# A change to a kernel

A Trainium2 kernel in raw Bass. Each change is traced through the code before it is run; then its result is given, and at the end why.

## The inputs

From the reference program:

~~~python
kernel_name = 'mk_xattn_ffn_d2_seqx_r8_6004d9'
~~~

The reference program's inputs, by name, type and shape:

~~~text
x: float32 [8, 256, 128]
ctx_1024: float32 [8, 256, 128]
mask_BxSxS2_ik1: int32 [8, 256, 256]
mask_BxS2_bf1: bool [8, 256]
L0_xattn_w_q: float32 [128, 128]
L0_xattn_w_k: float32 [128, 128]
L0_xattn_w_v: float32 [128, 128]
L0_xattn_w_o: float32 [128, 128]
L0_ffn_gate_weight: float32 [32, 128]
L0_ffn_e_score_correction_bias: float32 [32]
L0_ffn_experts_gate_up: float32 [32, 128, 128]
L0_ffn_experts_down: float32 [32, 128, 64]
L0_ffn_shared_gate_w: float32 [128, 128]
L0_ffn_shared_up_w: float32 [128, 128]
L0_ffn_shared_down_w: float32 [128, 128]
L1_xattn_ln_x_g: float32 [128]
L1_xattn_ln_x_b: float32 [128]
L1_xattn_ln_l_g: float32 [128]
L1_xattn_ln_l_b: float32 [128]
L1_xattn_qn_g: float32 [64]
L1_xattn_kn_g: float32 [64]
L1_xattn_Wq: float32 [128, 1024]
L1_xattn_Wkv: float32 [128, 2048]
L1_xattn_Wout: float32 [1024, 128]
L1_xattn_bout: float32 [128]
L1_ffn_router_w: float32 [8, 128]
L1_ffn_W1: float32 [8, 128, 512]
L1_ffn_b1: float32 [8, 512]
L1_ffn_W2: float32 [8, 512, 128]
L1_ffn_b2: float32 [8, 128]
~~~

## The kernel

This version passes the check below. Parts that the changes do not touch are left out, as marked.

~~~python
from contextlib import ExitStack
import numpy as np
import concourse.bass as bass
from concourse import mybir
F32 = mybir.dt.float32
F16 = mybir.dt.float16
BF16 = mybir.dt.bfloat16
I32 = mybir.dt.int32
U32 = mybir.dt.uint32
U8 = mybir.dt.uint8
ALU = mybir.AluOpType
ACT = mybir.ActivationFunctionType
AX = mybir.AxisListType
ds = bass.ds
P = 128
D = 128
B = 8
S = 256
T = B * S
NT = T // P
QT = S // P
# ... lines 22 to 29 left out
        self.engine, self.sem, self.base, self.steps = engine, sem, 0, 0
# ... lines 31 to 63 left out
def project_layer0(nc, io, keep):
    with ExitStack() as ctx:
# ... lines 66 to 91 left out
        jobs = [("k", g) for g in range(4)] + [("v", g) for g in range(4)]
        jobs += [(kind, g) for g in range(4) for kind in ("t", "q")]
        order = {job: n for n, job in enumerate(jobs)}
        split = [n for n, job in enumerate(jobs) if job[0] != "v"]
# ... lines 96 to 99 left out
        def _(sp):
# ... lines 101 to 108 left out
            for i, name in enumerate(("k", "q")):
                sp.wait_ge(hi_done, order[(name, 3)] + 1)
                sp.wait_ge(lo_done, lows(order[(name, 3)]))
                at = 2 if name == "k" else 0
                sp.dma_start(io["parts"].rearrange("a p t -> p a t")[:, at:at + 2, :],
                             parts[:, at:at + 2, :]).then_inc(stored, 16)
# ... lines 115 to 125 left out
        def _(act):
            layer_norm_all_act(act, centred, squared, var_done, root_done, nrm, squares, small, 1)
            for n, (kind, g) in enumerate(jobs):
                act.wait_ge(bank_ready, n + 1)
                if kind == "v":
                    act.copy(v_all[:, 4 * g:4 * g + 4, :], banks[n % 4][:].rearrange("p (t d) -> p t d", t=4)).then_inc(hi_done, 1)
                    continue
                out = x_hi if kind == "t" else parts[:, 0 if kind == "q" else 2, :]
                act.copy(out[:, 512 * g:512 * g + 512], banks[n % 4][:]).then_inc(hi_done, 1)
        @block.tensor
        def _(pe):
# ... lines 137 to 140 left out
            for n, (kind, g) in enumerate(jobs):
# ... lines 142 to 164 left out
        def _(dve):
# ... lines 166 to 181 left out
            for n, (kind, g) in enumerate(jobs):
# ... lines 183 to 188 left out
def attend_layer0(nc, io, keep):
    with ExitStack() as ctx:
# ... lines 191 to 198 left out
        nothing = keep["nothing"]
# ... lines 200 to 203 left out
        probs = [sb(f"b_probs{i}", [P, QT, 2, S], F32) for i in range(2)]
# ... lines 205 to 207 left out
        summed = sb("b_summed", [P, S], F32)
        inverse = sb("b_inverse", [P, S], F32)
        mixed = sb("b_mixed", [P, S], F32)
# ... lines 211 to 213 left out
        mix = psum("b_mix", [P, 512])
# ... lines 215 to 219 left out
        scored, exp_done, weighed, mix_taken = (sem(n) for n in (
            "scored", "exp_done", "weighed", "mix_taken"))
        inverted, att_done, out_ready, added = sem("inverted"), sem("att_done"), sem("out_ready"), sem("added")
        block = ctx.enter_context(nc.Block())
        def wide(buf, kt, g):
            at = (kt * 2 + g) * 8 * P
            return v_wide[buf][:, at:at + 8 * (P + K0)].rearrange("p (h s) -> p h s", s=P + K0)[:, :, 0:K0]
        @block.sync
        def _(sp):
            def load(b, par):
                if not (isinstance(b, int) and b < 2):
# ... lines 231 to 233 left out
                for stack, rows in ((q_stack[par], (q_hi, q_hi, q_lo)), (k_stack[par], (k_hi, k_lo, k_hi))):
                    for i, part in enumerate(rows):
# ... lines 236 to 252 left out
        def _(pool):
# ... lines 254 to 256 left out
            def place_values(b, par):
                for kt in range(QT):
                    for g in range(2):
                        values = v_all[:, ds(QT * b + kt, 1), 64 * g:64 * g + 64].rearrange("p t (h j) -> p (t h) j", j=K0)
                        ins = nc.gpsimd.tensor_tensor(wide(par, kt, g), values, bc(nothing[:], (P, 8, K0), 2), ALU.add)
# ... lines 262 to 270 left out
        def _(pe):
            def row_scores_of(b, par, p):
                for qt in range(QT):
                    first = isinstance(b, int) and b == 0 and p == 0
# ... lines 275 to 282 left out
            def turn_max(b):
                pe.wait_ge(neg_done, b + 1)
                if not (isinstance(b, int) and b < 2):
                    pe.wait_ge(added, b - 1)
                pe.transpose(misc[0:QT * H0, 0:P], neg_max[:], ident32[:]).then_inc(turned, 1)
            def scores_of(b, par, p):
                if not (isinstance(b, int) and b == 0 and p < 2):
                    pe.wait_ge(exp_done, b * NP0 + p - 1)
                for kt in range(QT):
                    for i in range(2):
                        pe.matmul(scores[p % 2][:, kt, i, :], k_stack[par][:, 2 * p + i, P * kt:P * kt + P],
                                  q_stack[par][:, 2 * p + i, :], start=(i == 0), stop=False, skip_group_check=True)
                    mm = pe.matmul(scores[p % 2][:, kt], ident16[:], bias_k[:, ds(QT * b + kt, 1), :].to_broadcast((P, 2, S)),
                                   start=False, stop=True, skip_group_check=True)
                mm.then_inc(scored, 1)
            def weigh(b, par, p):
                pe.wait_ge(exp_done, b * NP0 + p + 1)
                g = p // 4
                if p % 4 == 0 and not (isinstance(b, int) and b == 0 and g == 0):
                    pe.wait_ge(mix_taken, 2 * b + g)
                for i in range(2):
                    for kt in range(QT):
                        at = ((kt * 2 + g) * 8 + (2 * p + i) % 8) * P
                        mm = pe.matmul(mix[:, 0:S], v_wide[par][:, at:at + P], probs[p % 2][:, kt, i, :],
                                       start=(p % 4 == 0 and i == 0 and kt == 0), stop=(p % 4 == 3 and i == 1 and kt == 1))
# ... lines 308 to 346 left out
        def _(act):
            def take_mix(b, g):
                act.wait_ge(weighed, NP0 * b + 4 * g + 4)
                if not (isinstance(b, int) and b == 0):
                    act.wait_ge(att_done, b)
                act.copy(summed[64 * g:64 * g + 64, :], mix[64:128, 0:S])
                act.copy(mixed[64 * g:64 * g + 64, :], mix[0:64, 0:S]).then_inc(mix_taken, 1)
            def take_rows(b):
                act.wait_ge(turned, b + 1)
                if not (isinstance(b, int) and b == 0):
                    act.wait_ge(max_in, 16 * QT * b)
                act.copy(neg_rows[:], misc[0:QT * H0, 0:P]).then_inc(rows_done, 1)
            def step(b, ahead=True):
                for p in range(NP0):
                    act.wait_ge(scored, b * NP0 + p + 1)
                    if not (isinstance(b, int) and b == 0 and p < 2):
                        act.wait_ge(weighed, b * NP0 + p - 1)
                    act.activation(probs[p % 2][:], scores[p % 2][:], ACT.Exp, scale=K0 ** -0.5).then_inc(exp_done, 1)
# ... lines 365 to 378 left out
        def _(dve):
# ... lines 380 to 382 left out
            for par in range(2):
                for kt in range(QT):
                    for g in range(2):
                        at = (kt * 2 + g) * 8 * P + 64
                        ones = v_wide[par][:, at:at + 8 * (P + K0)].rearrange("p (h s) -> p h s", s=P + K0)
# ... lines 388 to 392 left out
            def maxima(b, par, p):
                for qt in range(QT):
                    dve.wait_ge(rows_ready, b * 2 * NP0 + 2 * p + qt + 1)
                    if p == 0 and qt == 0 and not (isinstance(b, int) and b == 0):
# ... lines 397 to 399 left out
            def negate(b):
                dve.wait_ge(max_done, (b + 1) * 2 * NP0)
                if not (isinstance(b, int) and b == 0):
# ... lines 403 to 405 left out
            def normalise(b):
                dve.wait_ge(mix_taken, 2 * (b + 1))
                dve.reciprocal(inverse[:], summed[:]).then_inc(inverted, 1)
                dve.wait_ge(inverted, b + 1)
                if not (isinstance(b, int) and b == 0):
                    dve.wait_ge(out_ready, b)
                dve.tensor_tensor(attended[:], mixed[:], inverse[:], ALU.mult).then_inc(att_done, 1)
            def add(b):
                dve.wait_ge(out_ready, b + 1)
                rows = xr[:, ds(QT * b, QT), :]
                dve.tensor_tensor(rows, misc[:, 0:S].rearrange("p (t d) -> p t d", t=QT), rows,
# ... lines 417 to 448 left out
def experts_layer0(nc, io, keep):
    with ExitStack() as ctx:
# ... lines 451 to 457 left out
        nothing = keep["nothing"]
# ... lines 459 to 520 left out
        def _(pool):
            def split(j, k, par):
                pool.wait_ge(w_in[par], 16 * (j + 1))
                if not (isinstance(k, int) and k < 2):
# ... lines 525 to 535 left out
        def _(pe):
# ... lines 537 to 551 left out
            def down(k, par, c):
                n = NCH * k + c
                pe.wait_ge(hidden_done, n + 1)
                first = isinstance(k, int) and k == 0
                last = isinstance(k, int) and k == PAIRS
                pe.matmul(acc[:, CH * c:CH * c + CH], w[par][:, 2, :], hidden[c % 2][:], start=first, stop=last).then_inc(down_done, 1)
            def chunk(k, par, c, routed=True):
                n = NCH * k + c
                cols = slice(CH * c, CH * c + CH)
                first = isinstance(k, int) and k == 0 and c == 0
# ... lines 562 to 570 left out
            def pair(j, k, par, routed=True):
                pe.wait_ge(w_lo_done, k + 1)
                for c in range(NCH):
# ... lines 574 to 576 left out
                    elif not (isinstance(k, int) and k == 0):
# ... lines 578 to 600 left out
        def _(act):
            layer_norm_all_act(act, centred, squared, var_done, root_done, nrm, squares, small, 1)
            for g in range(4):
                act.wait_ge(turned, g + 1)
                act.copy(x_hi[:, CH * g:CH * g + CH], ring[g][:]).then_inc(hi_done, 1)
            act.wait_ge(logits_done, 1)
            act.activation(score[:].rearrange("p t e -> p (t e)"), misc[:], ACT.Sigmoid).then_inc(scored, 1)
            def silus(k):
                for c in range(NCH):
                    n = NCH * k + c
                    act.wait_ge(gate_ready, n + 1)
                    if not (isinstance(k, int) and k == 0 and c < 2):
# ... lines 613 to 618 left out
            for g in range(4):
                act.copy(y_t[:, CH * g:CH * g + CH], acc[:, CH * g:CH * g + CH]).then_inc(y_taken, 1)
        @block.vector
        def _(dve):
# ... lines 623 to 633 left out
            def hiddens(k, routed=True):
                for c in range(NCH):
# ... lines 636 to 640 left out
                    if not (isinstance(k, int) and k == 0 and c < 2):
# ... lines 642 to 688 left out
            for g in range(4):
                dve.wait_ge(y_turned, g + 1)
                rows = xr[:, 4 * g:4 * g + 4, :]
                dve.tensor_tensor(rows, ring[g][:].rearrange("p (t d) -> p t d", t=4), rows, ALU.add).then_inc(y_added, 1)
H1 = 16
D1 = 64
HU = H1 // 2
PU = HU // 2
NK1 = 2 * S
KT = NK1 // P
MROW1 = D1
def prepare_layer1(nc, io, keep):
    with ExitStack() as ctx:
# ... lines 702 to 712 left out
        wq, wkv = sb("wq", [P, H1 * D1], F32), sb("wkv", [P, 2 * H1 * D1], F32)
        norm_w = sb("norm_w", [P, 4], F32)
        q_gain, k_gain = sb("q_gain", [P, D1], F32), sb("k_gain", [P, D1], F32)
# ... lines 716 to 736 left out
            sp.wait_ge(mask_done, 1)
            sp.dma_start(io["mask_bias"], mask_bias[:]).then_inc(mask_out, 16)
            sp.wait_ge(mask_out, 16)
        @block.gpsimd
        def _(pool):
            pool.wait_ge(mask_in, 16)
            nc.gpsimd.tensor_scalar(mask_bias[:], mask8[:], 0.0, MASKED, ALU.is_equal, ALU.mult).then_inc(mask_done, 1)
            pool.wait_ge(w_hi_done, 1)
            nc.gpsimd.tensor_tensor(wq_lo[:], wq[:], wq_hi[:], ALU.subtract).then_inc(mask_done, 1)
            pool.wait_ge(w_hi_done, 2)
            nc.gpsimd.tensor_tensor(wkv_lo[:], wkv[:], wkv_hi[:], ALU.subtract).then_inc(mask_done, 1)
            pool.wait_ge(mask_done, 3)
        @block.scalar
        def _(act):
            layer_norm_all_act(act, centred, squared, var_done, root_done, ctx_nrm, squares, small, 1)
            act.wait_ge(wq_in, 16)
            act.copy(wq_hi[:], wq[:]).then_inc(w_hi_done, 1)
            act.wait_ge(wkv_in, 16)
            act.copy(wkv_hi[:], wkv[:]).then_inc(w_hi_done, 1)
            layer_norm_all_act(act, centred, squared, var_done, root_done, nrm, squares, small, 2)
            layer_norm_all_act(act, centred, squared, var_done, root_done, lat_nrm, squares, small, 3)
            for n in range(8):
                hi = keep["ctx_hi"] if n < 4 else keep["lat_hi"]
                act.wait_ge(bank_taken, n + 1)
                act.copy(hi[:, 512 * (n % 4):512 * (n % 4) + 512], turned[n % 2][:]).then_inc(hi_done, 1)
        @block.tensor
        def _(pe):
            for n in range(8):
                pe.wait_ge(ctx_done if n < 4 else lat_done, 1)
                if n >= 4:
                    pe.wait_ge(bank_taken, n - 3)
                rows = ctx_nrm if n < 4 else lat_nrm
                for i in range(4):
                    mm = pe.transpose(banks[n % 4][:, P * i:P * i + P], rows[:, 4 * (n % 4) + i, :], ident32[:])
                mm.then_inc(bank_ready, 1)
        @block.vector
        def _(dve):
            chain = Chain(dve, steps)
            dve.wait_ge(ctx_in, 16)
            inv = layer_norm_all(dve, chain, centred, squared, var_done, root_done, ctx_rows, ctx_nrm, squares, small, 1)
            dve.tensor_tensor(ctx_nrm[:], ctx_nrm[:], bc(inv, (P, NT, D), 2), ALU.mult).then_inc(ctx_done, 1)
            inv = layer_norm_all(dve, chain, centred, squared, var_done, root_done, xr, nrm, squares, small, 2)
            chain.then(dve.tensor_tensor(nrm[:], nrm[:], bc(inv, (P, NT, D), 2), ALU.mult))
            dve.wait_ge(small_in, 64)
            chain.then(dve.tensor_tensor(xr[:], xr[:], bc(bout[:], (P, NT, D), 1), ALU.add))
            inv = layer_norm_all(dve, chain, centred, squared, var_done, root_done, nrm, lat_nrm, squares, small, 3)
            dve.tensor_tensor(lat_nrm[:], lat_nrm[:], bc(inv, (P, NT, D), 2), ALU.mult).then_inc(lat_done, 1)
            chain.then(dve.tensor_tensor(keep["qk_gain"][:], q_gain[:], k_gain[:], ALU.mult))
            chain.then(dve.tensor_scalar(keep["qk_gain"][:], keep["qk_gain"][:], D1 ** -0.5, None, ALU.mult))
            def take(n):
                at = 0 if n < 4 else 2
                dve.wait_ge(bank_ready, n + 1)
                if n >= 2:
                    dve.wait_ge(hi_done, n - 1)
                    dve.wait_ge(lo_done, n - 1)
                dve.tensor_scalar(turned[n % 2][:], banks[n % 4][:], norm_w[:, at:at + 1], norm_w[:, at + 1:at + 2],
                                  ALU.mult, ALU.add).then_inc(bank_taken, 1)
            def low(n):
                hi, lo = (keep["ctx_hi"], keep["ctx_lo"]) if n < 4 else (keep["lat_hi"], keep["lat_lo"])
                cols = slice(512 * (n % 4), 512 * (n % 4) + 512)
                dve.wait_ge(hi_done, n + 1)
                dve.tensor_tensor(lo[:, cols], turned[n % 2][:], hi[:, cols], ALU.subtract).then_inc(lo_done, 1)
            take(0)
            for n in range(8):
                if n < 7:
                    take(n + 1)
                low(n)
def plan_step(s, first, last):
    p = s % PU
    prepare = not (last and s >= PU)
    ahead = not (last and s == 2 * PU - 1)
    rows = [("r", i, qt) for i in range(2) for qt in range(QT)] + [("neg",)] if ahead else []
    before = [] if first and s == 0 else [("w", -1, kt) for kt in range(KT)]
    jobs = []
    if prepare:
        jobs = [[("k", t) for t in range(KT)] + [("q", t) for t in range(QT)],
                [("v", t) for t in range(KT)],
                [("tk", t) for t in range(KT)] + [("tq", t) for t in range(QT)],
                []][p]
    if s == 1 and not first:
        jobs = [("o",)] + jobs
    head = [("s", 0, 0), ("s", 0, 1)]
    tail = [("s", 1, 0), ("s", 1, 1)] + [("w", 0, kt) for kt in range(KT)]
    atoms = head + before + rows + tail if p == PU - 1 else rows + head + before + tail
    out, done = [], 0
    for n, atom in enumerate(atoms):
        out.append(atom)
        due = min(len(jobs), (n + 1) * (len(jobs) + 1) // len(atoms))
        while done < due:
            out.append(jobs[done])
            done += 1
    out += jobs[done:]
    if prepare and p == 1:
        at = out.index(("s", 0, 1)) + 1
        out[at:at] = [("root",)]
        out += [("split", j) for j in range(4)]
    if prepare and p == 2:
        at = out.index(("neg",)) + 1
        out[at:at] = [("split", j) for j in range(4, 6)]
    if ahead:
        out.append(("m",))
    return out
MISC = ("k", "q", "v", "tk", "tq", "o", "m")
START = [("k", t) for t in range(KT)] + [("q", t) for t in range(QT)] + [("root",)] + [("v", t) for t in range(KT)] \
    + [("split", j) for j in range(6)] + [("tk", t) for t in range(KT)] + [("tq", t) for t in range(QT)] \
    + [("r", i, qt) for i in range(2) for qt in range(QT)] + [("neg",), ("m",)]
def misc_uses(events):
    return sum(1 for e in events if e[0] in MISC)
class Batch:
    STEPS = 2 * PU
    def __init__(self, b, first=False, last=False):
        self.b, self.first, self.last = b, first, last
        whole = sum(misc_uses(plan_step(s, False, False)) for s in range(self.STEPS))
        self.misc = misc_uses(START) if first else misc_uses(START) - 1 + whole * b
    def steps(self):
        use = self.misc
        for s in range(self.STEPS):
            events = []
            for e in plan_step(s, self.first, self.last):
                events.append((e, use))
                if e[0] in MISC:
                    use = use + 1
            yield s, events
def attend_layer1(nc, io, keep):
    with ExitStack() as ctx:
        def sb(name, shape, dt):
            return ctx.enter_context(nc.sbuf_tensor("e_" + name, shape, dt))
        def psum(name, shape):
            return ctx.enter_context(nc.psum_tensor("e_" + name, shape, F32))
        def sem(name):
            return ctx.enter_context(nc.semaphore("e_" + name))
        xr, ident32, ident16 = keep["xr"], keep["ident32"], keep["ident16"]
        q_stack = [sb(f"q_stack{i}", [P, HU, S], F16) for i in range(2)]
        k_stack = [sb(f"k_stack{i}", [P, HU, NK1], F16) for i in range(2)]
        q_high = [sb(f"q_high{i}", [P, HU, S], F16) for i in range(2)]
        k_high = [sb(f"k_high{i}", [P, HU, NK1], F16) for i in range(2)]
        v_ones = [sb(f"v_ones{i}", [P, KT, HU, P], F32) for i in range(2)]
        raw = sb("raw", [P, 6, HU, D1], F32)
        squares = [sb(f"squares{i}", [P, HU, D1], F32) for i in range(2)]
        sum_sq = sb("sum_sq", [P, 6 * HU], F32)
        inv = sb("inv", [P, 6 * HU], F32)
        natural = sb("natural", [P, 6, HU, P], F16)
        probs = [sb(f"probs{i}", [P, KT, S], F32) for i in range(2)]
        row_max = sb("row_max", [P, 2, QT], F32)
        neg_max = sb("neg_max", [P, 2 * QT], F32)
        neg_rows = [sb(f"neg_rows{i}", [2 * QT, P], F16) for i in range(2)]
        mixed = sb("mixed", [P, S], F32)
        summed = sb("summed", [P, S], F32)
        inverse = sb("inverse", [P, S], F32)
        attended = sb("attended", [P, H1 // 2, S], F32)
        row_scores = [psum(f"row_scores{i}", [P, NK1]) for i in range(QT)]
        scores = [psum(f"scores{i}", [P, KT, S]) for i in range(2)]
        mix = psum("mix", [P, 512])
        misc = psum("misc", [P, 512])
        cleared, fixed = sem("cleared"), sem("fixed")
        misc_ready, misc_taken = sem("misc_ready"), sem("misc_taken")
        squared, summed_sq, root_done, inv_steps, inv_done, normed, gained, hi_done, lo_done = (sem(n) for n in (
            "squared", "summed_sq", "root_done", "inv_steps", "inv_done", "normed", "gained", "hi_done", "lo_done"))
        copied = [sem(f"copied{i}") for i in range(2)]
        rows_ready, max_done, neg_done, max_in = (sem(n) for n in ("rows_ready", "max_done", "neg_done", "max_in"))
        scored, exp_done, weighed, mix_taken, inverted, att_done = (sem(n) for n in (
            "scored", "exp_done", "weighed", "mix_taken", "inverted", "att_done"))
        COPIES = 5
        UB = 2
        block = ctx.enter_context(nc.Block())
        def flow(engine, program):
            program(Batch(0, first=True))
            with engine.Fori(1, B - 1) as b:
                program(Batch(b))
            program(Batch(B - 1, last=True))
        @block.sync
        def _(sp):
            def finish(b, par, unit):
                if not (isinstance(unit, int) and unit < 2):
                    sp.wait_ge(scored, HU * (unit - 1))
                sp.dma_start(k_high[par][0:D1, :, :], k_stack[par][0:D1, :, :]).then_inc(copied[par], 16)
                sp.dma_start(q_high[par][0:D1, :, :], q_stack[par][D1:P, :, :]).then_inc(copied[par], 16)
# ... lines 914 to 918 left out
            def place_max(q, par, p, rows):
                sp.dma_start(q_high[par][MROW1:MROW1 + 1, 2 * p:2 * p + 2, :].rearrange("o h (t c) -> o (h t) c", t=QT), neg_rows[rows][:]).then_inc(max_in, 16)
# ... lines 921 to 927 left out
            def batch(bt):
                for s, events in bt.steps():
                    b, hf, p = bt.b, s // PU, s % PU
                    for (name, *rest), use in events:
# ... lines 932 to 934 left out
                        if name == "m":
                            sp.wait_ge(misc_taken, use + 1)
                            q = 2 * PU * b + s + 1
                            place_max(q, hf if p < PU - 1 else 1 - hf, (p + 1) % PU, (s + 1) % 2)
            flow(sp, batch)
        @block.gpsimd
        def _(pool):
# ... lines 942 to 944 left out
            def unit(u):
                def norm(j):
                    pool.wait_ge(inv_done, u + 1)
                    nc.gpsimd.tensor_tensor(raw[:, j], raw[:, j], bc(inv[:, HU * j:HU * j + HU], (P, HU, D1), 2),
                                            ALU.mult).then_inc(normed, 1)
                def low(j):
                    at = slice(D1, P) if j < KT else slice(0, D1)
                    hi = slice(0, D1) if j < KT else slice(D1, P)
                    pool.wait_ge(hi_done, 6 * u + j + 1)
                    nc.gpsimd.tensor_tensor(natural[:, j, :, at], raw[:, j], natural[:, j, :, hi],
# ... lines 955 to 963 left out
        def _(pe):
# ... lines 965 to 968 left out
            def shared(event, use, b, hf):
                name, *rest = event
                if not (isinstance(use, int) and use == 0):
                    pe.wait_ge(misc_taken, use)
                if name in ("k", "v", "q"):
                    t = rest[0]
                    of_ctx = name != "q" and t < QT
                    hi, lo = (keep["ctx_hi"], keep["ctx_lo"]) if of_ctx else (keep["lat_hi"], keep["lat_lo"])
                    at = ds(S * b + P * (t % QT), P)
                    w = ("wq_hi", "wq_lo") if name == "q" else ("wkv_hi", "wkv_lo")
                    col = (H1 * D1 if name == "v" else 0) + HU * D1 * hf
                    cols = slice(col, col + HU * D1)
                    three(misc[:], hi[:, at], lo[:, at], keep[w[0]][:, cols], keep[w[1]][:, cols]).then_inc(misc_ready, 1)
            def turn(j, use, u):
                pe.wait_ge(misc_taken, use)
                pe.wait_ge(lo_done, 6 * u + j + 1)
                for h in range(HU):
                    mm = pe.transpose(misc[:].bitcast(F16)[:, P * h:P * h + P], natural[:, j, h, :], ident16[:])
                mm.then_inc(misc_ready, 1)
            def turn_max(use, q):
                pe.wait_ge(misc_taken, use)
                pe.wait_ge(neg_done, q + 1)
                pe.transpose(misc[0:2 * QT, 0:P], neg_max[:], ident32[:]).then_inc(misc_ready, 1)
            def rows(q, par, p, i, qt):
                if not (isinstance(q, int) and q == 0 and i == 0):
                    pe.wait_ge(max_done, 4 * q + 2 * i + qt - 1)
                h = 2 * p + i
                pe.matmul(row_scores[qt][:], q_high[par][:, h, P * qt:P * qt + P], k_high[par][:, h, :],
                          start=True, stop=True).then_inc(rows_ready, 1)
            pe.wait_ge(keep["wout_in"], 16)
            use = 0
            for e in START:
                if e[0] in ("k", "q", "v"):
                    shared(e, use, 0, 0)
                elif e[0] in ("tk", "tq"):
                    turn(e[1] + (KT if e[0] == "tq" else 0), use, 0)
                elif e[0] == "r":
                    if e[1:] == (0, 0):
                        pe.wait_ge(copied[0], 16 * COPIES)
                        pe.wait_ge(fixed, 32)
                        pe.wait_ge(cleared, 8)
                    rows(0, 0, 0, *e[1:])
                elif e[0] == "m":
                    turn_max(use, 0)
                use += e[0] in MISC
            def batch(bt):
                b = bt.b
                for s, events in bt.steps():
                    hf, p = s // PU, s % PU
                    q = 2 * PU * b + s
                    for event, use in events:
                        name, *rest = event
                        if name in ("k", "q", "v"):
                            shared(event, use, b + hf, 1 - hf)
                        elif name in ("tk", "tq"):
                            turn(rest[0] + (KT if name == "tq" else 0), use, UB * b + hf + 1)
                        elif name == "m":
                            turn_max(use, q + 1)
                        elif name == "o":
                            pe.wait_ge(misc_taken, use)
                            project(b)
                        elif name == "r":
                            par = hf if p < PU - 1 else 1 - hf
                            if p == PU - 1 and tuple(rest) == (0, 0):
                                pe.wait_ge(copied[par], 16 * COPIES * (b + 1 if par else b + 2))
                            rows(q + 1, par, (p + 1) % PU, *rest)
                        elif name == "s":
                            i, half = rest
                            g, h = 2 * q + i, 2 * p + i
                            if i == 0 and half == 0:
                                pe.wait_ge(max_in, 16 * (q + 1))
                            if half == 0 and not (bt.first and s == 0):
                                pe.wait_ge(exp_done, g - 1)
                            for kt in (2 * half, 2 * half + 1):
                                out = scores[i][:, kt, :]
                                cols = slice(P * kt, P * kt + P)
                                pe.matmul(out, k_stack[hf][:, h, cols], q_stack[hf][:, h, :], start=True, stop=False)
                                mm = pe.matmul(out, k_high[hf][:, h, cols], q_high[hf][:, h, :], start=False, stop=True)
                            if half:
                                mm.then_inc(scored, 1)
                        elif name == "w":
                            weigh(2 * q + rest[0], (hf if rest[0] == 0 or p else 1 - hf), (2 * p + rest[0]) % HU, rest[0] % 2, rest[1])
            def weigh(g, par, h, buf, kt):
                if kt == 0:
                    pe.wait_ge(exp_done, g + 1)
                    if not (isinstance(g, int) and g == 0):
                        pe.wait_ge(mix_taken, g)
                mm = pe.matmul(mix[:, 0:S], v_ones[par][:, kt, h, :], probs[buf][:, kt, :], start=(kt == 0), stop=(kt == KT - 1))
                if kt == KT - 1:
                    mm.then_inc(weighed, 1)
            def project(b):
                pe.wait_ge(att_done, H1 // 2 * b)
                for qt in range(QT):
                    for pair in range(H1 // 2):
                        mm = pe.matmul(misc[:, P * qt:P * qt + P], attended[:, pair, P * qt:P * qt + P], keep["wout"][:, pair, :],
                                       start=(pair == 0), stop=(pair == H1 // 2 - 1))
                mm.then_inc(misc_ready, 1)
            flow(pe, batch)
            for kt in range(KT):
                weigh(H1 * B - 1, 1, HU - 1, 1, kt)
            pe.wait_ge(misc_taken, FINAL_USE)
            project(B)
        @block.scalar
        def _(act):
            def shared(event, use, par, u):
                name, *rest = event
                act.wait_ge(misc_ready, use + 1)
                if name in ("k", "q"):
                    j = rest[0] + (KT if name == "q" else 0)
                    if not (isinstance(u, int) and u == 0):
                        act.wait_ge(lo_done, 6 * u)
                    act.copy(raw[:, j], misc[:].rearrange("p (h d) -> p h d", h=HU)).then_inc(misc_taken, 1)
                    act.wait_ge(misc_taken, use + 1)
                    if not (isinstance(u, int) and u == 0 and j < 2):
                        act.wait_ge(summed_sq, 6 * u + j - 1)
                    act.activation(squares[j % 2][:], raw[:, j], ACT.Square).then_inc(squared, 1)
                elif name == "v":
                    act.copy(v_ones[par][:, rest[0], :, 0:D1], misc[:].rearrange("p (h d) -> p h d", h=HU)).then_inc(misc_taken, 1)
                elif name in ("tk", "tq"):
                    stack = k_stack[par] if name == "tk" else q_stack[par]
                    act.copy(stack[:, :, P * rest[0]:P * rest[0] + P],
                             misc[:].bitcast(F16).rearrange("p (h t) -> p h t", h=HU)).then_inc(misc_taken, 1)
            def take_rows(use, q, buf):
                act.wait_ge(misc_ready, use + 1)
                if not (isinstance(q, int) and q < 2):
                    act.wait_ge(max_in, 16 * (q - 1))
                act.copy(neg_rows[buf][:], misc[0:2 * QT, 0:P]).then_inc(misc_taken, 1)
            def roots(u):
                act.wait_ge(summed_sq, 6 * (u + 1))
                act.activation(sum_sq[:], sum_sq[:], ACT.Sqrt, scale=1.0 / D1).then_inc(root_done, 1)
            use = 0
            for e in START:
                if e[0] == "m":
                    take_rows(use, 0, 0)
                elif e[0] in MISC:
                    shared(e, use, 0, 0)
                elif e[0] == "root":
                    roots(0)
                use += e[0] in MISC
            def take_mix(q, g, i):
                act.wait_ge(weighed, g + 1)
                if i == 0 and not (isinstance(q, int) and q == 0):
                    act.wait_ge(att_done, q)
                at = slice(D1 * i, D1 * i + D1)
                act.copy(summed[at, :], mix[D1:P, 0:S])
                act.copy(mixed[at, :], mix[0:D1, 0:S]).then_inc(mix_taken, 1)
            def batch(bt):
                b = bt.b
                for s, events in bt.steps():
                    hf, p = s // PU, s % PU
                    q = 2 * PU * b + s
                    for event, use in events:
                        name, *rest = event
                        if name == "m":
                            take_rows(use, q + 1, (s + 1) % 2)
                        elif name == "o":
                            pass
                        elif name in MISC:
                            shared(event, use, 1 - hf, UB * b + hf + 1)
                        elif name == "root":
                            roots(UB * b + hf + 1)
                        elif name == "s" and rest[1] == 1:
                            g = 2 * q + rest[0]
                            act.wait_ge(scored, g + 1)
                            if not (bt.first and s == 0):
                                act.wait_ge(weighed, g - 1)
                            act.activation(probs[rest[0]][:], scores[rest[0]][:], ACT.Exp).then_inc(exp_done, 1)
                        elif name == "w" and rest[1] == KT - 1:
                            take_mix(q, 2 * q + rest[0], rest[0] % 2)
            flow(act, batch)
            take_mix(2 * PU * B - 1, H1 * B - 1, 1)
        @block.vector
        def _(dve):
            for par in range(2):
                dve.memset(v_ones[par][:, :, :, D1:P], 1.0).then_inc(cleared, 1)
            dve.wait_ge(cleared, 6)
            for par in range(2):
                dve.memset(k_high[par][MROW1:MROW1 + 1, :, :], 1.0).then_inc(cleared, 1)
            chain = Chain(dve, inv_steps)
            def sum_squares(u, j):
                dve.wait_ge(squared, 6 * u + j + 1)
                if j == 0 and not (isinstance(u, int) and u == 0):
                    dve.wait_ge(inv_done, u)
                dve.tensor_reduce(sum_sq[:, HU * j:HU * j + HU], squares[j % 2][:], AX.X, ALU.add).then_inc(summed_sq, 1)
            def invert(u):
                dve.wait_ge(root_done, u + 1)
                if not (isinstance(u, int) and u == 0):
                    dve.wait_ge(normed, 6 * u)
                chain.start(u)
                chain.then(dve.tensor_scalar(inv[:], sum_sq[:], 1e-8, None, ALU.max))
                dve.reciprocal(inv[:], inv[:]).then_inc(inv_done, 1)
            def high(u, j):
                dve.wait_ge(normed, 6 * u + j + 1)
                at = slice(0, D1) if j < KT else slice(D1, P)
                if j >= KT:
                    dve.tensor_tensor(raw[:, j], raw[:, j], bc(keep["qk_gain"][:], (P, HU, D1), 1), ALU.mult).then_inc(gained, 1)
                    dve.wait_ge(gained, QT * u + j - KT + 1)
                dve.tensor_copy(natural[:, j, :, at], raw[:, j]).then_inc(hi_done, 1)
            def maximum(q, i, qt):
                dve.wait_ge(rows_ready, 4 * q + 2 * i + qt + 1)
                if i == 0 and qt == 0 and not (isinstance(q, int) and q == 0):
                    dve.wait_ge(neg_done, q)
                dve.tensor_reduce(row_max[:, i, qt:qt + 1], row_scores[qt][:], AX.X, ALU.max).then_inc(max_done, 1)
            def negate(q, use_before):
                dve.wait_ge(max_done, 4 * (q + 1))
                if use_before is not None:
                    dve.wait_ge(misc_ready, use_before)
                dve.tensor_scalar(neg_max[:], row_max[:].rearrange("p i t -> p (i t)"), -1.0, None, ALU.mult).then_inc(neg_done, 1)
            for e in START:
                if e[0] in ("k", "q"):
                    sum_squares(0, e[1] + (KT if e[0] == "q" else 0))
                elif e[0] == "root":
                    invert(0)
                elif e[0] == "split":
                    high(0, e[1])
                elif e[0] == "r":
                    maximum(0, *e[1:])
                elif e[0] == "neg":
                    negate(0, None)
            def scale(q, pair):
                dve.wait_ge(mix_taken, 2 * (q + 1))
                dve.reciprocal(inverse[:], summed[:]).then_inc(inverted, 1)
                dve.wait_ge(inverted, q + 1)
                dve.tensor_tensor(attended[:, pair, :], mixed[:], inverse[:], ALU.mult).then_inc(att_done, 1)
            def add(b, use):
                dve.wait_ge(misc_ready, use + 1)
                rows = xr[:, ds(QT * (b - 1), QT), :]
                dve.tensor_tensor(rows, misc[:, 0:S].rearrange("p (t d) -> p t d", t=QT), rows, ALU.add).then_inc(misc_taken, 1)
            def batch(bt):
                b = bt.b
                for s, events in bt.steps():
                    hf, p = s // PU, s % PU
                    q = 2 * PU * b + s
# ... lines 1202 to 1204 left out
                    for event, use in events:
# ... lines 1206 to 1212 left out
                        elif name in ("k", "q"):
                            sum_squares(u, rest[0] + (KT if name == "q" else 0))
# ... lines 1215 to 1224 left out
                        elif name == "w" and rest == [-1, KT - 1]:
                            if s == 1 and not bt.first and ("o",) in [e for e, _ in events[events.index((event, use)):]]:
                                waiting = True
                            else:
                                scale(q - 1, (s - 1) % (2 * PU))
            flow(dve, batch)
            scale(2 * PU * B - 1, H1 // 2 - 1)
            dve.wait_ge(misc_ready, FINAL_USE + 1)
            rows = xr[:, QT * (B - 1):QT * B, :]
            dve.tensor_tensor(rows, misc[:, 0:S].rearrange("p (t d) -> p t d", t=QT), rows, ALU.add).then_inc(misc_taken, 1)
def final_use():
    uses = None
    for _, events in Batch(B - 1, last=True).steps():
        event, at = events[-1]
        uses = at + (event[0] in MISC)
# ... lines 1240 to 1249 left out
def experts_layer1(nc, io, keep, out):
    with ExitStack() as ctx:
# ... lines 1252 to 1311 left out
        def _(sp):
# ... lines 1313 to 1318 left out
            def rows_out(e, buf):
                sp.wait_ge(y_taken, NCHUNK + e)
                for i, (at, n) in enumerate(tiles):
                    sp.dma_start(io["answers"][ds((e - 1) * CAP + at, n), :], y_rows[buf][0:n, i, :]).then_inc(y_out[buf], 16)
# ... lines 1323 to 1352 left out
        def _(pe):
# ... lines 1354 to 1423 left out
            def hiddens(e):
                for fb in range(FB):
# ... lines 1426 to 1428 left out
                    at = ds(e, 1)
                    three(hid[fb][:, 0:CAP], w1_hi[:, at, w].rearrange("p e f -> p (e f)"), w1_lo[:, at, w].rearrange("p e f -> p (e f)"),
                          x_hi[:, cols], x_lo[:, cols]).then_inc(hid_ready, 1)
            def answers(e, buf):
                pe.wait_ge(hid_taken, FB * (NCHUNK + e))
                pe.wait_ge(y_taken, NCHUNK + e - 2)
                for i, (at, n) in enumerate(tiles):
                    for fb in range(FB):
                        mm = pe.matmul(yb[buf][0:n, P * i:P * i + P], hidden[buf][:, fb, at:at + n],
# ... lines 1438 to 1448 left out
        def _(act):
            act.wait_ge(keep["w1_in"], 16)
            act.copy(w1_hi[:, 0], w1[:, 0]).then_inc(w_hi_done, 1)
            layer_norm_all_act(act, centred, squared, var_done, root_done, nrm, squares, small, 1)
            act.copy(w1_hi[:, 1:E1], w1[:, 1:E1]).then_inc(w_hi_done, 1)
            for g in range(4):
                act.wait_ge(turned, g + 1)
                act.copy(x_hi[:, 512 * g:512 * g + 512], hid[g][:]).then_inc(hi_done, 1)
            def relu(e, n, fb, buf, width):
                act.wait_ge(hid_ready, n + 1)
                act.activation(hidden[buf][:, fb, 0:width], hid[fb][:, 0:width], ACT.Relu,
# ... lines 1460 to 1469 left out
            for g in range(-(-ST // 4)):
# ... lines 1471 to 1474 left out
                act.copy(x_hi[:, 512 * g:512 * g + n], hid[g % 4][:, 0:n]).then_inc(hi_done, 1)
            def relus_of(e, buf):
                act.wait_ge(y_ready, NCHUNK + e - 2)
                for fb in range(FB):
                    relu(e, FB * (NCHUNK + e - 1) + fb, fb, buf, CAP)
# ... lines 1480 to 1484 left out
        def _(dve):
# ... lines 1486 to 1537 left out
            for n, (t, c) in enumerate(compares):
# ... lines 1539 to 1550 left out
                for cells, op, at in ops:
                    ins = dve.tensor_scalar(compared[:, n % 2, cells], bank[:, cells], mine, None, op, ALU.add, accum_out=counts[:, t, at:at + 1])
# ... lines 1553 to 1578 left out
            def rows_of(e, buf, uses=None):
                dve.wait_ge(y_ready, NCHUNK + e)
                if uses is not None:
                    dve.wait_ge(y_out[buf], 16 * len(tiles) * uses)
                bias = b2[:, ds(e, 1), :]
                dve.tensor_tensor(y_rows[buf][:, 0:2, :], yb[buf][:, 0:2 * P].rearrange("p (t d) -> p t d", t=2),
                                  bias.to_broadcast((P, 2, D)), ALU.add)
                n = tiles[2][1]
                dve.tensor_tensor(y_rows[buf][0:n, 2, :], yb[buf][0:n, 2 * P:3 * P], bias[0:n].rearrange("p e d -> p (e d)"),
# ... lines 1588 to 1598 left out
def build(nc, io, out, stop=99):
    with ExitStack() as ctx:
# ... lines 1601 to 1608 left out
            "nothing": sb("nothing", [P, 8], F32),
# ... lines 1610 to 1627 left out
        with ExitStack() as layer1:
# ... lines 1629 to 1632 left out
            for name in ("wq_hi", "wq_lo"):
                keep[name] = sb1(name, [P, H1 * D1], F16)
            for name in ("wkv_hi", "wkv_lo"):
                keep[name] = sb1(name, [P, 2 * H1 * D1], F16)
            keep["wout"] = sb1("wout", [P, H1 // 2, D], F32)
            keep["qk_gain"] = sb1("qk_gain", [P, D1], F32)
# ... lines 1639 to 1666 left out
def layout(inputs):
    a = {k: np.asarray(v) for k, v in inputs.items()}
    mask = a["mask_BxSxS2_ik1"]
    def rows(x):
# ... lines 1671 to 1677 left out
    return {
# ... lines 1679 to 1685 left out
        "ctx_rows": rows(a["ctx_1024"]),
# ... lines 1687 to 1697 left out
        "x_rows": rows(a["x"]),
# ... lines 1699 to 1714 left out
~~~

## The check

Each version is built for the chip and then run in the instruction-level simulator with its race detector on. The run must end, and the outputs must be finite and agree with the reference within bounds. A version can fail by a data race, a semaphore race, a deadlock, NaN or inf, wrong values, a read of memory that it has not written, or a refusal by the build. The simulator fills memory that was never written with NaN and refuses most reads of bytes that still belong to an earlier tile. The race detector takes semaphore waits and drains, with what follows from them, as order. Queue order serves between TensorE's matmuls and transposes, except in the row-tile case below; on another engine it does not order a compute instruction's write after an earlier compute instruction's read, whatever the distance. It also counts as data races, when nothing orders them, two engines on one PSUM bank and 32-partition quadrant, reads included; two matmuls from different row tiles of one tiling mode into one bank and quadrant; and two Pool instructions in which different Q7 cores both read or both write the same 16 partitions, the cores being counted from each operand's start partition. A wait on an engine's compute instruction covers its earlier compute instructions. Most reads of SBUF or PSUM bytes last written under another tensor's name are refused, padding included.

## Change 1, to the kernel above

~~~diff
--- before.py
+++ after.py
@@ -1051,9 +1051,9 @@
             def weigh(g, par, h, buf, kt):
                 if kt == 0:
                     pe.wait_ge(exp_done, g + 1)
-                    if not (isinstance(g, int) and g == 0):
-                        pe.wait_ge(mix_taken, g)
-                mm = pe.matmul(mix[:, 0:S], v_ones[par][:, kt, h, :], probs[buf][:, kt, :], start=(kt == 0), stop=(kt == KT - 1))
+                    if not (isinstance(g, int) and g < 2):
+                        pe.wait_ge(mix_taken, g - 1)
+                mm = pe.matmul(mix[:, S * buf:S * buf + S], v_ones[par][:, kt, h, :], probs[buf][:, kt, :], start=(kt == 0), stop=(kt == KT - 1))
                 if kt == KT - 1:
                     mm.then_inc(weighed, 1)
             def project(b):
@@ -1110,8 +1110,8 @@
                 if i == 0 and not (isinstance(q, int) and q == 0):
                     act.wait_ge(att_done, q)
                 at = slice(D1 * i, D1 * i + D1)
-                act.copy(summed[at, :], mix[D1:P, 0:S])
-                act.copy(mixed[at, :], mix[0:D1, 0:S]).then_inc(mix_taken, 1)
+                act.copy(summed[at, :], mix[D1:P, S * i:S * i + S])
+                act.copy(mixed[at, :], mix[0:D1, S * i:S * i + S]).then_inc(mix_taken, 1)
             def batch(bt):
                 b = bt.b
                 for s, events in bt.steps():
~~~

### Trace

1. The hunks, in order.
 - `weigh`: the guard goes from `g == 0` / `mix_taken >= g` to `g < 2` / `mix_taken >= g - 1`, and the output moves from `mix[:, 0:S]` to `mix[:, S*buf:S*buf+S]`.
 - `take_mix`: both ScalarE copies now read `mix[..., S*i:S*i+S]`.
 - Touched: PSUM tensor `mix`, semaphore `mix_taken`, SBUF `summed` and `mixed` (same destinations as before).

2. Shapes. `mix = psum("mix", [P, 512])` in F32 is 2048 bytes per partition, exactly one bank. With S = 256, half 0 is bytes 0..1023 and half 1 is bytes 1024..2047. Both halves are in bounds and share one bank. No allocation changes.

3. Do writer and reader choose the same half? PE passes `rest[0] % 2` as `buf`, and ACT passes `rest[0] % 2` as `i`. Event ("w", -1, kt) gives 1 for g = 2q-1, and ("w", 0, kt) gives 0 for g = 2q. The closing `weigh(H1*B - 1, 1, HU - 1, 1, kt)` pairs with `take_mix(..., 1)`. The halves agree with g's parity everywhere.

4. Does `start=(kt == 0)` on one half harm the other? It clears written-bits over the whole bank. PE runs all four kt of one g before the next g, so the other half's group is already complete; its data stays. No partial sum is lost.

5. Is a half overwritten before it is read? weigh(g) waits `mix_taken >= g - 1`, so takes 0..g-2 are complete, and take(g-2) is the last reader of that half. At g = 0 and 1 nothing was there before. Same-half reuse is ordered.

6. Now the shared bank: may the matmuls of weigh(g) run beside the copies of take(g-1)? The old wait `mix_taken >= g` excluded this; the new one omits take(g-1). Other waits have to be searched.

7. Odd g = 2q+1, taken in the next step. ACT runs take(2q) at ("w", 0, 3), then `take_rows` at that step's ("m",), which raises `misc_taken`. SP waits `misc_taken >= use + 1` before `place_max`, and PE's next ("s", 0, 0) waits `max_in`, before weigh(2q+1). That chain places take(2q) first, so this direction is ordered while the steps prepare ahead.

8. Even g = 2q, with q = 1, the first batch's step s = 1, p = 1. Atoms are 4 rows, neg, s00, s01, four ("w", -1, kt) at indices 7..10, s10, s11 at 11 and 12, and ("w", 0, kt) at 13..16. The four v jobs fall due by (n+1)*5//17, after n = 3, 6, 10 and 13.
 - ACT order: exp(2) at s01, then take(1) at index 10, the third v copy, exp(3), then take(2).
 - PE order: weigh(1), the third v job, scores for g = 3, then weigh(2) kt = 0.

9. PE's waits between weigh(1) and weigh(2):
 - The third v job waits `misc_taken` for the second job, whose ACT copy precedes take(1).
 - s10 waits `exp_done >= g - 1 = 2`, i.e. exp(1).
 - weigh(2) waits `exp_done >= 3`, i.e. exp(2), ahead of take(1) on ACT, and `mix_taken >= 1`, i.e. take(0).
 - The fourth v job, whose wait would cover the third copy and hence take(1), comes after weigh(2)'s kt = 0 matmul.
 None of these covers take(1).

10. Could VectorE close it? `scale(0)` waits `mix_taken >= 2`, but the rows of this step and their `max_done` waits stand before it in the plan (`rows + head + before + tail` for p < 3). PE does not wait on `att_done` here. For p = 3 the order is head, before, rows, so a later maximum can carry that order back to PE; p = 0..2 have no such path. At s = 4 (p = 0), one job falls after n = 12, but its wait is for the job at n = 9, before the take at index 10. Open there too.

11. Consequence: ACT reads `mix[64:128, 256:512]` and `mix[0:64, 256:512]` while TensorE may write `mix[:, 0:256]` on all 128 partitions. The Trainium skill's PSUM page says two engines on one bank and 32-partition quadrant collide even at disjoint columns. Take(1) and weigh(2) both become eligible after weigh(1), with only other PE work between them, so nothing orders the pair.

12. Weighing: no cyclic wait appears, since the new wait is weaker; parity and values agree; operands remain legal. The forecast is a PSUM bank conflict reported as a data race, first in attend_layer1 between weigh(2) and take_mix of g = 1.

Verdict before the run: it fails with a data race (chance of passing: 4 in 100).

### Result

The version failed with a data race.

~~~text
PsumBankConflict: PSUM bank conflict (core 0): PE WRITE(e_mix) and the earlier Activation READ(e_mix) both use PSUM bank 6, partitions 0-31, and nothing orders them: the earlier instruction is Activation instruction #264 and engine PE is only synchronized with Activation instructions through #262.
Prior Instruction I-5710 : ACT TensorCopy out=[dt.float32@e_mixed_set+16384:[[256, 64], [1, 256]]] in=[dt.float32@e_mix_set+256:[[512, 64], [1, 256]]]  update:S[e_mix_taken]++1
Current Instruction I-3806 :  PE Matmult wait:S[e_mix_taken]>=1 out=[dt.float32@e_mix_set:[[512, 128], [1, 256]]] in=[dt.float32@e_probs0_set:[[1024, 128], [1, 256]], dt.float32@e_v_ones0_set+256:[[4096, 128], [1, 128]]] start_tensor_calc=True stop_tensor_calc=False tile_size=(128, 128) tile_position=(0, 0) 
~~~

## Why change 1 failed

Another version passed the same check. Against the failing version:

~~~diff
--- before.py
+++ after.py
@@ -817,11 +817,14 @@
         jobs = [("o",)] + jobs
     head = [("s", 0, 0), ("s", 0, 1)]
     tail = [("s", 1, 0), ("s", 1, 1)] + [("w", 0, kt) for kt in range(KT)]
-    atoms = head + before + rows + tail if p == PU - 1 else rows + head + before + tail
+    if p == PU - 1:
+        atoms = head + rows[:2] + before[:2] + rows[2:] + before[2:] + tail
+    else:
+        atoms = rows[:2] + before + rows[2:] + head + tail
     out, done = [], 0
     for n, atom in enumerate(atoms):
         out.append(atom)
-        due = min(len(jobs), (n + 1) * (len(jobs) + 1) // len(atoms))
+        due = (n + 1) * len(jobs) // len(atoms)
         while done < due:
             out.append(jobs[done])
             done += 1
@@ -1051,9 +1054,9 @@
             def weigh(g, par, h, buf, kt):
                 if kt == 0:
                     pe.wait_ge(exp_done, g + 1)
-                    if not (isinstance(g, int) and g < 2):
-                        pe.wait_ge(mix_taken, g - 1)
-                mm = pe.matmul(mix[:, S * buf:S * buf + S], v_ones[par][:, kt, h, :], probs[buf][:, kt, :], start=(kt == 0), stop=(kt == KT - 1))
+                    if not (isinstance(g, int) and g == 0):
+                        pe.wait_ge(mix_taken, g)
+                mm = pe.matmul(mix[:, 0:S], v_ones[par][:, kt, h, :], probs[buf][:, kt, :], start=(kt == 0), stop=(kt == KT - 1))
                 if kt == KT - 1:
                     mm.then_inc(weighed, 1)
             def project(b):
@@ -1110,8 +1113,8 @@
                 if i == 0 and not (isinstance(q, int) and q == 0):
                     act.wait_ge(att_done, q)
                 at = slice(D1 * i, D1 * i + D1)
-                act.copy(summed[at, :], mix[D1:P, S * i:S * i + S])
-                act.copy(mixed[at, :], mix[0:D1, S * i:S * i + S]).then_inc(mix_taken, 1)
+                act.copy(summed[at, :], mix[D1:P, 0:S])
+                act.copy(mixed[at, :], mix[0:D1, 0:S]).then_inc(mix_taken, 1)
             def batch(bt):
                 b = bt.b
                 for s, events in bt.steps():
~~~

The fault is in `attend_layer1`. The matmul carries `wait:S[e_mix_taken]>=1`, starts a group in columns 0..255 and reads `e_probs0_set`, so it is `weigh` for g = 2, since the new guard waits `mix_taken, g - 1`. The earlier read, `e_mix_set+256` into `e_mixed_set+16384`, is the second copy of `take_mix` for g = 1. Its increment is the second of `mix_taken`, but the wait is met after the first.

`mix` is 512 fp32 values per partition, one 2 KiB bank, so separate halves still share bank and quadrants. PE's `exp_done >= 3` covers only exp(2), which ACT issues before that take. The latest ACT work that PE has waited for is the copy of the second v job, through the third v job's `misc_taken` wait. That copy is the last ACT instruction before the take's two copies, which fits the message's #262 against #264. The deciding rule, one bank and quadrant for two engines even at disjoint columns, comes from the PSUM skill page and the message.

In the passing version, the hunk at `weigh` restores `pe.wait_ge(mix_taken, g)` and the output `mix[:, 0:S]`. For g = 2 it needs both takes finished, which cures the overlap. The hunk at `take_mix` only matches the column choice. The hunks in `plan_step` reorder events and jobs; the restored wait orders this pair without them. A chip would be harmed when the two overlap: the page gives `PSUM_COLLISION` and wrong data for colliding reads. That overlap on a chip was not run.

The trace in hindsight. The forecast was right. Steps 8 and 9 decided it: they follow s = 1 of the first batch and find no wait of PE that covers the take of g = 1. Recounting gives 17 atoms, v jobs after n = 3, 6, 10 and 13, `exp_done` thresholds 2 and 3, and `mix_taken` threshold 1, all as written. The result settles the pair named in step 11 and confirms that disjoint halves of the bank do not help. Step 10's path through VectorE at p = 3 rests partly on left-out VectorE lines, and its open case at s = 4 was not reported by this run.

To carry over. When a PSUM buffer is split in halves to relax a wait, check whether both halves lie in one 2 KiB bank and share a 32-partition quadrant; if so, a matmul into one half still needs an order against another engine's read of the other half.
